# A change to a kernel

A Trainium2 kernel in raw Bass. Each change is traced through the code before it is run; then its result is given, and at the end why.

## The inputs

The reference program's inputs, by name, type and shape:

~~~text
x: float32 [3125, 256]
src: int32 [53125]
dst: int32 [53125]
edge_type_200: int32 [53125]
edge_weight: float32 [53125]
L0_gnn_Ws: float32 [4, 256, 64]
L0_gnn_bs: float32 [4, 64]
L0_gnn_aw: float32 [4, 129]
L0_gnn_ab: float32 [4]
L0_ffn_gate_w: float32 [256, 16]
L0_ffn_gate_b: float32 [16]
L0_ffn_w1: float32 [16, 256, 512]
L0_ffn_w2: float32 [16, 256, 512]
L0_ffn_w3: float32 [16, 512, 256]
L1_gnn_rel_emb: float32 [200, 256]
L1_gnn_weight_neighbor: float32 [256, 256]
L1_gnn_a: float32 [768, 1]
L1_gnn_W3: float32 [768, 768]
L1_gnn_loop_weight: float32 [256, 256]
L1_gnn_evolve_loop_weight: float32 [256, 256]
L1_ffn_attention_mask: float32 [8, 1, 1, 256]
L1_ffn_wr: float32 [256, 1]
L1_ffn_br: float32 [1]
L1_ffn_w1: float32 [256, 1024]
L1_ffn_b1: float32 [1024]
L1_ffn_w2: float32 [1024, 256]
L1_ffn_b2: float32 [256]
~~~

## The kernel

This version passes the check below. Parts that the changes do not touch are left out, as marked.

~~~python
from contextlib import ExitStack
import numpy as np
import concourse.bass as bass
from concourse import mybir
F32 = mybir.dt.float32
I32 = mybir.dt.int32
BF16 = mybir.dt.bfloat16
ALU = mybir.AluOpType
ACT = mybir.ActivationFunctionType
AX = mybir.AxisListType
P = 128
DEPTH = 4
TPG = 4
# ... lines 14 to 28 left out
def build(nc, a, out):
# ... lines 30 to 41 left out
    MT += -MT % DEPTH
# ... lines 43 to 82 left out
    before = sb("before", [P, P])
# ... lines 84 to 89 left out
    def hold(eng, name):
        eng.sem_inc(turn[name], 1)
    def ring(G, depth):
# ... lines 93 to 114 left out
        def back(eng, s, g, n, per=1, extra=0):
            if not isinstance(g, int) or g - n >= 0:
# ... lines 117 to 137 left out
    class Dense:
# ... lines 139 to 159 left out
        def inverse(self, dve, link, i, t0, n):
            at = bass.ds(t0, n)
            dve.wait_ge(self.std, i + 1)
            hold(dve, "dve")
# ... lines 164 to 171 left out
        def scalar_std(self, act, i, t0, n):
            act.wait_ge(self.spread, i + 1)
            hold(act, "act")
# ... lines 175 to 180 left out
        def norm(self, dve, at):
            t, q, r = at
            self.back(dve, self.turned, t, CH)
            if self.leaving and (not isinstance(t, int) or t >= CH):
                dve.wait_ge(self.leaving[r], q * 16)
            self.normalised(self.xn[:, r, :], t).then_inc(self.normed, 1)
        def scaled(self, act, at):
            t, q, r = at
            self.back(act, self.turned, t, CH)
            if self.leaving and (not isinstance(t, int) or t >= CH):
# ... lines 191 to 306 left out
    GROUPS = [-(-n * u // TPG) for n, u in zip(UNITS, TPUS)]
    ST = [g * TPG for g in GROUPS]
# ... lines 309 to 689 left out
    with ExitStack() as c:
# ... lines 691 to 732 left out
        with nc.Block() as block:
# ... lines 734 to 802 left out
            def _(dve):
# ... lines 804 to 851 left out
                def features(at):
                    t, q, r = at
                    if not isinstance(t, int) or t >= CH:
# ... lines 855 to 859 left out
                    if isinstance(t, int) and t == NT - 4:
                        es.merge(dve, (lines[:, :, :], lines_b))
                    if isinstance(t, int) and t == NT - 2:
# ... lines 863 to 873 left out
                    if FIRST_HOT <= k + 1 < NBLK:
                        es.row_hots(act, k + 1, rows)
                    es.take(act, k, psS[:, 2 - k % 2, :], block0)
                    if k >= 1:
                        es.keep_turned(act, k - 1, psS[:, 3, :], ordered)
                es.keep_turned(act, NBLK - 1, psS[:, 3, :], ordered)
                dn.run_act(act)
            @block.tensor
            def _(pe):
                pe.wait_ge(consts, 16)
                pe.wait_ge(es.totals, 1)
                es.count(pe, psS[:, 0, :], psS[:, 1, :])
                for k in range(NBLK):
                    es.place_turned(pe, k, rows, moved, psS[:, 2 - k % 2, :])
                    if k >= 1:
                        es.turn_block(pe, k - 1, psS[:, 3, :], block0)
                    if k == 3:
                        es.turn_units(pe, psS[:, 0, :])
                es.turn_block(pe, NBLK - 1, psS[:, 3, :], block0)
                pe.wait_ge(wready, 2)
                dn.run_pe(pe, wcat)
                es.turn(pe, lines, banks)
    end_phase()
    def edge_phase(l, c, table, width, accw, acc, heads, post):
        tag = f"e{l}_"
        tpu = TPUS[l]
        units = TPG // tpu
        rows = sb(tag + "rows", [P, DEPTH, TPG, width + (R // 2 if l else 0)], c=c)
        gidx = sb(tag + "gidx", [P, DEPTH, TPG], I32, c=c)
        kinds = KINDS[l]
        oh = sb(tag + "oh", [P, DEPTH, TPG, P], BF16 if l else F32, c=c)
        erow = sb(tag + "edge_row", [P, DEPTH, TPG, kinds, P], BF16, c=c)
        ohR = sb(tag + "relation_hot", [P, 2, 2, TPG, P], BF16, c=c) if l else None
        ohT = sb(tag + "ohT", [P, 2, TPG, P], BF16, c=c)
        off_row = sb(tag + "off_row", [P, TPG, P], BF16, c=c) if l else None
        psA = ps(tag + "psA", [P, 2, 512], c)
        sc = sb(tag + "sc", [P, 2, TPG, heads], c=c) if l else \
            psA[:, :, 256:256 + TPG * heads].rearrange("p b (t h) -> p b t h", t=TPG)
        psO = ps(tag + "psO", [P, 4, 512], c)
        names = ("oh_ready", "ohT_ready", "ohR_ready", "off_ready", "own_e", "own_used", "score", "weight", "payload",
                 "summed", "added", "gidx_ready", "counted", "table_done", "acc_zero", "weight_kept")
        S = {n: sem(tag + n) for n in names}
        terms = heads * 3
        seen = sb(tag + "own_of_unit", [P, terms, UNITS_L[l]], BF16, c=c)
        ownT = sb(tag + "own_turned", [NT, terms, P], BF16, c=c)
        at_tile = sb(tag + "at_tile", [NT, UNITS_L[l]], BF16, c=c)
        own_turned, own_placed, own_spread, own_kept, tile_marked = (
            sem(tag + n) for n in ("own_turned", "own_placed", "own_spread", "own_kept", "tile_marked"))
        fetched = [sem(tag + f"rows_landed{r}") for r in range(DEPTH)]
        row_landed = [sem(tag + f"edge_row_landed{r}") for r in range(DEPTH)]
        chain = sem(tag + "chain")
        pipeline, locate, back = ring(GROUPS[l], DEPTH)
        with nc.Block() as block:
            @block.sync
            def _(sp):
                if post.get("sync"):
                    post["sync"](sp, S)
                else:
                    sp.wait_ge(S["acc_zero"], 2)
                def step(s, dyn):
                    at = locate(s, dyn, 0)
                    if at is None:
                        return
                    g, q, r = at
                    back(sp, S["ohT_ready"], g, DEPTH)
                    if l:
                        back(sp, S["ohR_ready"], g, DEPTH)
                    sp.dma_start(erow[:, r, :, :, :].rearrange("p t k e -> p (t k e)"),
                                 seg_d[l][bass.ds(g * TPG, TPG), :].rearrange("t w -> (t w)").partition_broadcast(P))\
                        .then_inc(row_landed[r], 16)
                pipeline(sp, 0, 0, step, post.get("sync_besides", ()))
            @block.gpsimd
            def _(pool):
                nc.gpsimd.memset(acc[:, NT // 2:, :], 0.0).then_inc(S["acc_zero"], 1)
                def step(s, dyn):
                    at = locate(s, dyn, 0)
                    if at is None:
                        return
                    g, q, r = at
                    back(pool, S["summed"], g, DEPTH)
# ... lines 954 to 959 stand in the diff
                            .then_inc(fetched[r], 16)
                pipeline(pool, 0, 0, step)
            @block.vector
            def _(dve):
                v = nc.vector
                v.memset(acc[:, 0:NT // 2, :], 0.0).then_inc(S["acc_zero"], 1)
                link = Chain(dve, chain).link
                v.tensor_scalar(at_tile[:, :], unit_tile[l][0:NT, 0:UNITS_L[l]], unumber[0:NT, 0:1], None, ALU.is_equal)\
                    .then_inc(tile_marked, 1)
                per = min(4, terms)
                for k in range(terms // per):
                    dve.wait_ge(own_turned, k + 1)
                    v.tensor_copy(ownT[:, k * per:(k + 1) * per, :],
                                  psO[0:NT, k, 0:per * P].rearrange("p (k n) -> p k n", n=P)).then_inc(own_placed, 1)
                for k in range(terms):
                    dve.wait_ge(own_spread, k + 1)
                    v.tensor_copy(seen[:, k, :], psO[:, 3 if k % 2 else k // 2 % 3, 0:UNITS_L[l]])\
                        .then_inc(own_kept, 1)
                dve.wait_ge(S["acc_zero"], 2)
                if post.get("bulk"):
                    post["bulk"](dve, S, link)
                def onehots(at):
                    g, q, r = at
                    dve.wait_ge(row_landed[r], q * 16 + 16)
                    back(dve, S["own_e"], g, 2)
                    hold(dve, "dve")
                    if l:
                        for k, n in ((0, P), (1, R - P)):
                            ins = v.tensor_scalar(ohR[0:n, r % 2, k, :, :], erow[0:n, r, :, 1, :],
                                                  unumber[0:n, k:k + 1], None, ALU.is_equal)
                        ins.then_inc(S["ohR_ready"], 1)
                    else:
                        v.tensor_scalar(ohT[:, r % 2, :, :], erow[:, r, :, 0, :], unumber[:, 0:1], None, ALU.is_equal)\
                            .then_inc(S["ohT_ready"], 1)
                    if l:
                        back(dve, S["summed"], g, DEPTH)
                        hold(dve, "dve")
                def tiles_of(at):
                    g, q, r = at
                    hold(dve, "dve")
                    return nc.values_load_multi_w_load_instructions(
                        unit_tile[l][0:1, bass.ds(g * units, units)], engines=[mybir.EngineType.DVE], min_val=0,
                        max_val=NT - 1, skip_runtime_bounds_check_because="starts counted up to a unit, less one")[1]
                def add(at, tiles, j):
                    g, q, r = at
                    if j == 0:
                        dve.wait_ge(S["summed"], g + 1)
                    if not (isinstance(g, int) and g == 0 and j == 0):
                        dve.wait_ge(S["added"], g * units + j)
                    d = acc[:, bass.ds(tiles[j], 1), :].rearrange("p a w -> p (a w)")
                    v.tensor_tensor(d, d, psO[:, units * (r % (4 // units)) + j, 0:accw], ALU.add).then_inc(S["added"], 1)
                def step(s, dyn):
                    nxt, now, last = (locate(s, dyn, d) for d in (2, 0, -2))
                    if last is not None:
                        tiles = tiles_of(last)
                    for j, score in enumerate(post["score"]):
                        if now is not None:
                            score(dve, v, now, rows, psA, sc, S, fetched)
                        if last is not None and j < units:
                            add(last, tiles, j)
                    if now is not None:
                        for payload in post["payload"]:
                            payload(dve, v, now, rows, psA, sc, oh, S)
                    if nxt is not None:
                        onehots(nxt)
                    if s == GROUPS[l] and post.get("dve_after"):
                        post["dve_after"](dve)
                pipeline(dve, 2, 2, step, post.get("dve_besides", ()))
            @block.scalar
            def _(act):
                def indices(at):
                    g, q, r = at
                    if not isinstance(g, int) or g >= DEPTH:
                        act.wait_ge(fetched[r], q * (16 * TPG))
                        hold(act, "act")
                    nc.scalar.activation(gidx[:, r, :], other[l][:, bass.ds(g * TPG, TPG)], ACT.Copy)\
                        .then_inc(S["gidx_ready"], 1)
                def turned_hots(at):
                    g, q, r = at
                    act.wait_ge(row_landed[r], q * 16 + 16)
# ... lines 1040 to 1058 left out
            def _(pe):
# ... lines 1060 to 1074 left out
                def step(s, dyn):
                    nxt, last = (locate(s, dyn, d) for d in (1, -1))
                    if nxt is not None:
# ... lines 1078 to 1084 left out
                        hold(pe, "pe")
                        for t in range(TPG):
# ... lines 1087 to 1094 left out
                    if last is not None:
# ... lines 1096 to 1100 left out
                        for t in range(TPG):
# ... lines 1102 to 1109 left out
    with ExitStack() as c2:
        acc0 = sb("acc0", [P, NT, A0], c=c2)
        with ExitStack() as c:
# ... lines 1113 to 1131 left out
            def l0_own(dve, v, at, rows, psA, sc, S, fetched):
                g, q, r = at
                dve.wait_ge(S["own_e"], g + 1)
                v.tensor_reduce(sc[:, r % 2, :, :], psA[:, r % 2, 0:TPG * H * 3]
                                .rearrange("p (t h j) -> p t h j", t=TPG, h=H), AX.X, ALU.add).then_inc(S["own_used"], 1)
            def l0_edge(dve, v, at, rows, psA, sc, S, fetched):
# ... lines 1138 to 1140 left out
                v.tensor_tensor(s, s, edge_term[:, bass.ds(g * TPG, TPG), :], ALU.add).then_inc(own_summed, 1)
            def l0_pair(dve, v, at, rows, psA, sc, S, fetched):
# ... lines 1143 to 1145 left out
                dve.wait_ge(fetched[r], q * (16 * TPG) + 16 * TPG)
                v.tensor_tensor(s, s, rows[:, r, :, D:D + H], ALU.add).then_inc(s_score, 1)
            def l0_clamp(dve, v, at, rows, psA, sc, S, fetched):
# ... lines 1149 to 1152 left out
            def spread(psA, r):
                return psA[:, r % 2, 3 * TPG * H:4 * TPG * H].rearrange("p (t h) -> p t h", t=TPG)
# ... lines 1155 to 1160 left out
            apart = sb("apart", [P, TPG, P], c=c)
            spaced = sem("l0_spaced")
            def l0_hot(act, at, rows, oh, S):
                g, q, r = at
                act.wait_ge(S["oh_ready"], g)
                hold(act, "act")
                for t in range(TPG):
                    ins = nc.scalar.activation(apart[:, t, :], iota[:, 0:P], ACT.Abs, scale=-1.0,
                                               bias=seg[0][:, bass.ds(g * TPG + t, 1)])
                ins.then_inc(spaced, 1)
                if not isinstance(g, int) or g >= DEPTH:
                    act.wait_ge(S["summed"], g - (DEPTH - 1))
# ... lines 1173 to 1175 left out
            def l0_payload(dve, v, at, rows, psA, sc, oh, S):
# ... lines 1177 to 1179 left out
                v.tensor_tensor(f, f, spread(psA, r).unsqueeze(3).to_broadcast([P, TPG, H, O]), ALU.mult)\
# ... lines 1181 to 1185 left out
            assert NB % 2 == 0 and DEPTH == 4 and HOT_TURNS + RUN_TURNS + W3_TURNS <= GROUPS[0] // DEPTH - 2
# ... lines 1187 to 1201 left out
            def l1_w3_sums(q, r):
                if r % 2 == 0:
                    j = (q - (HOT_TURNS + RUN_TURNS)) * 2 + r // 2
                    nc.vector.wait_ge(w3_loaded, 64)
                    hold(nc.vector, "dve")
# ... lines 1207 to 1209 left out
            def l1_hot(q, r):
                if r % 2 == 0:
                    b = (q - 1) * 2 + r // 2
                    hold(nc.vector, "dve")
# ... lines 1214 to 1216 left out
            def l1_runs(q, r):
                n = NB * CB
                if r % 2 == 0:
                    k = (q - (1 + HOT_TURNS)) * 2 + r // 2
                    nc.vector.wait_ge(bucket_marked, NB)
                    hold(nc.vector, "dve")
# ... lines 1223 to 1237 left out
        with ExitStack() as c:
# ... lines 1239 to 1460 left out
            with ExitStack() as cc:
# ... lines 1462 to 1483 left out
                xs = dn.xn[:, 0:DEPTH, :]
                ys = dn.xT[:, 0:DEPTH, :, :].rearrange("p s j n -> p s (j n)")
# ... lines 1486 to 1491 left out
                xland = [sem(f"m_xland{r}") for r in range(DEPTH)]
                wland = [sem(f"m_wland{r}") for r in range(WD)]
                ystored = [sem(f"m_ystored{r}") for r in range(DEPTH)]
# ... lines 1495 to 1510 left out
                with nc.Block() as block:
                    @block.sync
                    def _(sp):
                        def step(s, dyn):
                            t, q, r = locate(s, dyn, 0)
                            back(sp, S["h2"], t, WD)
                            hold(sp, "sp")
# ... lines 1518 to 1527 left out
                    def _(pool):
                        for s in range(1 - DEPTH, MT + 2):
                            t = s + DEPTH - 1
                            if t < MT:
                                if t >= DEPTH:
                                    pool.wait_ge(S["turned"], t - DEPTH + 1)
                                pool.indirect_dma_start(
                                    out=xs[:, t % DEPTH, :], out_offset=None, in_=token_d,
                                    in_offset=bass.IndirectOffsetOnAxis(ap=slot_row[:, 0, t:t + 1], axis=0))\
                                    .then_inc(xland[t % DEPTH], 16)
                            if s == 0:
                                nc.gpsimd.memset(ordered1, 0.0).then_inc(cleared, 1)
                            if s >= 2:
                                t = s - 2
                                pool.wait_ge(S["y_copied"], t + 1)
                                pool.indirect_dma_start(
                                    out=chosen_d,
                                    out_offset=bass.IndirectOffsetOnAxis(ap=slot_row[:, 1, t:t + 1], axis=0),
                                    in_=ys[:, t % DEPTH, :], in_offset=None).then_inc(ystored[t % DEPTH], 16)
# ... lines 1547 to 1549 left out
                        for r in range(DEPTH):
                            pool.wait_ge(ystored[r], 16 * (MT // DEPTH))
# ... lines 1552 to 1589 left out
                    def _(act):
                        for s in range(-1, MT + 1):
# ... lines 1592 to 1604 left out
                            if s >= 1:
                                t = s - 1
                                act.wait_ge(S["y"], t + 1)
                                if t >= DEPTH:
                                    act.wait_ge(ystored[t % DEPTH], t // DEPTH * 16)
                                nc.scalar.activation(ys[:, t % DEPTH, :], psY[t % 2][:, 0:D], ACT.Copy)\
                                    .then_inc(S["y_copied"], 1)
                    @block.tensor
                    def _(pe):
                        for s in range(-1, MT + 1):
                            if s + 1 < MT:
                                t = s + 1
                                pe.wait_ge(xland[t % DEPTH], t // DEPTH * 16 + 16)
                                if t >= 1:
                                    pe.wait_ge(S["xsT_ready"], t)
                                for j in range(KD):
                                    ins = pe.transpose(psX[:, j * P:(j + 1) * P],
                                                       xs[:, t % DEPTH, j * P:(j + 1) * P], ident[:, :])
# ... lines 1623 to 1652 left out
    with ExitStack() as c4:
# ... lines 1654 to 1656 left out
        with ExitStack() as c:
            wl = sb("wl", [P, KD, 2 * D], c=c)
            with ExitStack() as cc:
# ... lines 1660 to 1676 left out
                with nc.Block() as block:
# ... lines 1678 to 1771 left out
                    def _(act):
                        def step(s, dyn):
# ... lines 1774 to 1780 left out
                            if now is not None:
                                t, q, r = now
                                if not isinstance(t, int) or t >= CH:
                                    act.wait_ge(turned_kept, t - (CH - 1))
                                    hold(act, "act")
# ... lines 1786 to 1791 left out
                            if last is not None:
                                t, q, r = last
                                act.wait_ge(dn.product, t + 1)
                                if not isinstance(t, int) or t >= CH:
                                    act.wait_ge(fstored[r], q * 16)
                                hold(act, "act")
# ... lines 1798 to 1831 left out
            inverse = sb("inverse", [P, 2, TPG], c=c)
            over = sb("one_over_sum", [P, 2, TPG], c=c)
            pipeline, locate, back = ring(GROUPS[1], DEPTH)
            mine = sb("own_sum1", [P, 2, TPG], c=c)
            tail, own_summed, leaked = (sem("l1_" + n) for n in ("tail", "own_summed", "leaked"))
            away = sb("away", [P, TPG, R], BF16, c=c)
            measured = sem("l1_measured")
            def l1_counts(act, at, rows, oh, S):
# ... lines 1840 to 1842 left out
                hold(act, "act")
                for t in range(TPG):
                    ins = nc.scalar.activation(away[:, t, :], iota_b[:, :], ACT.Abs, scale=-1.0,
                                               bias=etype1[:, bass.ds(g * TPG + t, 1)])
                ins.then_inc(measured, 1)
                back(act, S["summed"], g, DEPTH)
# ... lines 1849 to 1851 left out
            def l1_own(dve, v, at, rows, psA, sc, S, fetched):
                g, q, r = at
                dve.wait_ge(S["own_e"], g + 1)
                v.tensor_reduce(mine[:, r % 2, :], psA[:, r % 2, 0:TPG * 3].rearrange("p (t j) -> p t j", t=TPG),
                                AX.X, ALU.add).then_inc(S["own_used"], 1)
            def l1_pair(dve, v, at, rows, psA, sc, S, fetched):
# ... lines 1858 to 1860 left out
                dve.wait_ge(fetched[r], q * (16 * TPG) + 16 * TPG)
                v.tensor_tensor(s, rows[:, r, :, 0:1], mine[:, r % 2, :].unsqueeze(2), ALU.add).then_inc(own_summed, 1)
            def l1_leak(dve, v, at, rows, psA, sc, S, fetched):
# ... lines 1864 to 1867 left out
            def l1_shift(dve, v, at, rows, psA, sc, S, fetched):
# ... lines 1869 to 1877 left out
            def l1_inverse(dve, v, at, rows, psA, sc, oh, S):
                g, q, r = at
                dve.wait_ge(S["weight"], g + 1)
                if not isinstance(g, int) or g >= 2:
                    dve.wait_ge(S["payload"], g - 1)
                v.tensor_tensor(inverse[:, r % 2, :], sc[:, r % 2, :, 0], over[:, r % 2, :], ALU.mult).then_inc(tail, 1)
            def l1_share(dve, v, at, rows, psA, sc, oh, S):
                g, q, r = at
                dve.wait_ge(tail, g + 1)
                hold(dve, "dve")
                for t in range(TPG):
                    ins = v.tensor_scalar(oh[:, r, t, :], iota_b[:, 0:P], seg[1][:, bass.ds(g * TPG + t, 1)],
# ... lines 1890 to 1894 left out
            def l1_act_beside(q, r):
                act = nc.scalar
                tile = loops[:, bass.ds(q - 1, 1), :].rearrange("p a n -> p (a n)")
                if r == 0:
                    hold(act, "act")
                    act.activation(staged[:, :, :].rearrange("p j n -> p (j n)"), tile[:, 0:D], ACT.Copy)\
                        .then_inc(staged_ready, 1)
                if r == 2:
                    act.wait_ge(looped, q)
                    hold(act, "act")
# ... lines 1905 to 1926 left out
        with ExitStack() as c:
# ... lines 1928 to 1937 left out
            with nc.Block() as block:
                @block.vector
                def _(dve):
                    v = nc.vector
                    link = Chain(dve, chain).link
                    def update(s, dyn):
# ... lines 1944 to 1949 left out
                        hold(dve, "dve")
# ... lines 1951 to 1953 left out
                        if not isinstance(t, int) or t >= 1:
                            dve.wait_ge(updated, t)
                            hold(dve, "dve")
# ... lines 1957 to 1964 left out
                def _(act):
                    def step(s, dyn):
                        soon, nxt = (locate(s, dyn, d) for d in (2, 1))
                        if nxt is not None:
# ... lines 1969 to 1975 left out
                            hold(act, "act")
                            nc.scalar.activation(deg[:, 1, bass.ds(t, 1)], deg[:, 0, bass.ds(t, 1)], ACT.Sign)\
                                .then_inc(received, 1)
                        if soon is not None:
                            t, q, r = soon
                            back(act, cturned, t, CH)
                            hold(act, "act")
# ... lines 1983 to 2322 left out
~~~

## The check

Each version is built for the chip and then run in the instruction-level simulator with its race detector on. The run must end, and the outputs must be finite and agree with the reference within bounds. A version can fail by a data race, a semaphore race, a deadlock, NaN or inf, wrong values, a read of memory that it has not written, or a refusal by the build. The simulator fills memory that was never written with NaN and refuses most reads of bytes that still belong to an earlier tile.

## Change 1, to the kernel above

~~~diff
--- before.py
+++ after.py
@@ -954,6 +954,10 @@
                     pool.wait_ge(S["gidx_ready"], g + 1)
                     hold(pool, "pool")
                     for t in range(TPG):
+                        if not isinstance(g, int) or g >= 1:
+                            before_r = (r - 1) % DEPTH
+                            pool.wait_ge(fetched[before_r], (q - (r == 0)) * (16 * TPG) + 16 * (t + 1))
+                            hold(pool, "pool")
                         pool.indirect_dma_start(
                             out=rows[:, r, t, 0:width], out_offset=None, in_=table,
                             in_offset=bass.IndirectOffsetOnAxis(ap=gidx[:, r, t:t + 1], axis=0))\
~~~

### Trace

1. The diff has one hunk, in the gpsimd `step` of `edge_phase`, inside `for t in range(TPG)`, before each row gather.
   - For every group but a literal `g == 0` it adds `before_r = (r - 1) % DEPTH`.
   - It adds a pool wait on `fetched[before_r]` for `(q - (r == 0)) * 64 + 16 * (t + 1)`.
   - It adds `hold(pool, "pool")`, which increments `turn["pool"]`.
   - No buffer, bank, shape or gather operand changes. The code serves both layers.

2. Index arithmetic, with DEPTH = 4, TPG = 4 and g = 4q + r.
   - g=0 adds no wait.
   - g=1 (q=0, r=1) waits on `fetched[0]` for 16, 32, 48, 64.
   - g=4 (q=1, r=0) waits on `fetched[3]` for (1-1)*64 + 16..64, the counts of group 3.
   - g=9 (q=2, r=1) waits on `fetched[0]` for 144, 160, 176, 192; group 8 raises it from 128 to 192.
   - The last group follows the same formula. The slot and round match group g-1 throughout, and `r` must be a Python integer, since `fetched[r]` already indexes a list. The addressing closes.

3. Can the waits hang? Group g-1 is issued earlier on the same pool stream. Its four gathers each give `.then_inc(fetched[r], 16)`, so 64 arrive without any later pool instruction. Group 0 needs nothing new. The largest threshold equals the total group g-1 produces. No cycle appears through `summed` or `gidx_ready`, because the added wait needs only DMAs already issued. Deadlock closes.

4. Can the count be overshot by a later round? `fetched[before_r]` next rises with group g+3, issued by the same pool after these waits. So only group g-1's increments can be in play beyond the base.

5. Is the base itself settled? For g=9 the base is 128, from groups 0 and 4. Group 8 was issued after `back(pool, S["summed"], g, DEPTH)`, meaning group 4 had been summed, and the index path waits `fetched[r], q * (16 * TPG)` before refilling `gidx`. Earlier rounds have fully landed. That part closes.

6. Which increments meet the intermediate values? At g=1, t=0 the wait is `fetched[0] >= 16`. Group 0 issued four gathers, t=0..3, all adding 16 to that one semaphore, with no waits between them in the group-0 path. Up to four DMAs are in flight on one counter. The Trainium skill's DMA page says a DMA's engines finish independently, each posting its own +1, and that two in-flight DMAs sharing a semaphore can fill each other's count. So 16 can be made of, say, 10 increments from gather 0 and 6 from gather 1. The same holds for 32 and 48. Only 64 is unambiguous.

7. Could something else order the four gathers before the wait? The waits ahead of group 1 are `summed` (skipped for g < 4) and `gidx_ready >= 2`. ACT's `indices` for g < DEPTH waits on no `fetched`. Nothing makes group 0 land first. Issue from one pool queue gives no completion order either: the skill's DMA page states that nothing orders DMAs across the 16 engines.

8. Do the new waits serialise later groups? Gather t of group 1 is issued after a count of 16*(t+1) on `fetched[0]`. That is a condition on group 0 and says nothing about gather t-1 of group 1, which adds to `fetched[1]`. At g=2, t=0 the wait is `fetched[1] >= 16`. All four gathers of group 1 have been issued, and none was waited on. The ambiguity repeats at g=9 with 144, 160 and 176, and in layer 1.

9. How do the existing waits on this semaphore compare? `l0_pair` and `l1_pair` use `q * (16 * TPG) + 16 * TPG`, and `indices` uses `q * (16 * TPG)`. Both are totals of a whole slot's gathers, where all increments must have come. The three intermediate thresholds are a new kind of wait.

10. Does data go wrong? The gather writes `rows[:, r, t, ...]` and reads `gidx[:, r, t:t+1]`, with its old guards intact. No consumer relies on the intermediate counts, so finite values should stay right. The extra `hold` only adds to `turn["pool"]`.

11. Weighing: addressing, progress and data are sound. The fault is in the waits for 16, 32 and 48 within a group of four unordered DMAs on one semaphore, which different increments can meet. It stands from group 1 of layer 0 on and is a matter of structure, so a race detector should report it before any value is compared. The forecast is a semaphore race.

Verdict before the run: it fails with a semaphore race (chance of passing: 14 in 100).

### Result

The version failed with a semaphore race.

~~~text
SemaphoreRace: Pool (I-2315) waits for semaphore $132 e0_rows_landed0 >= 16, which can be met by Pool (I-2302) (incremented it to 16) and also by Pool (I-2311) (incremented it to 64): on hardware the wait may pass after either.
~~~

## Trying a fix

Step 6 found this: `e0_rows_landed0` is `fetched[0]` of layer 0, the wait for 16 is group 1's at `t == 0`, and I-2302 and I-2311 are two Pool gathers adding to that semaphore, named at 16 and 64. A repair must count all of group g-1, so every threshold becomes the slot's total.

~~~diff
--- before.py
+++ after.py
@@ -957,5 +957,5 @@
                         if not isinstance(g, int) or g >= 1:
                             before_r = (r - 1) % DEPTH
-                            pool.wait_ge(fetched[before_r], (q - (r == 0)) * (16 * TPG) + 16 * (t + 1))
+                            pool.wait_ge(fetched[before_r], (q - (r == 0)) * (16 * TPG) + 16 * TPG)
                             hold(pool, "pool")
                         pool.indirect_dma_start(
~~~

Group 1 now waits for 64 on `fetched[0]`, group 9 for 192: totals that need all four gathers of the preceding group. Group g+3, the next to raise that slot, is issued after the wait on the same pool stream. Each gather still follows its counterpart in group g-1. Nothing circular arises, since those gathers are already issued. The remaining risk is the extra `hold` increments on `turn["pool"]`. Chance of passing: 90 in 100.

The patched version passed the check.

The run confirms that the full totals draw no objection from the check; the patched version was not run on a chip. The patch cures the ambiguity but adds more order than needed: no gather of a group is issued before all four of the preceding group have landed, and the waits at `t` = 1 to 3 repeat the one at `t` = 0. The stagger by `t` is given up. "A repair must count all of group g-1" is too strong: one semaphore per `t` would also name each gather.

## Why change 1 failed

The deciding rule comes from the message, and the Trainium skill's DMA page gives its reason: engines finish independently, so a partial total over DMAs in flight together on one semaphore names none of them.

On a chip the wait could indeed pass after either gather. By the code no bytes depend on it: the wait only delays a later issue. The kernel before the change had no such wait and passed. Only the checker objects, though a chip run is not run.

The trace in hindsight. Step 6 decided it, and the message confirms its threshold of 16. The patched version settles that the waits at the full total are accepted, as steps 3 to 5 and the end of step 6 argued. It also passed with the added `hold` calls of step 10. The other partial counts, 32 and 48, were not run separately.

To carry over. When a wait is added on a semaphore that several unordered DMAs raise, check that every increment which its value does not count is ordered after the wait or after the increments that it does count; a partial total over DMAs in flight together identifies no single transfer, even where nothing reads data on the strength of it.
